# A first full DLRM tower kernel in raw Bass: embedding gathers, a folded two-layer CIN and the top MLP, with hand-placed semaphores over five engines

A Trainium2 kernel in raw Bass, reviewed for correctness before it was run.

## The reference

~~~python
import numpy as np
import jax
import jax.numpy as jnp
def _softmax(x, axis=-1):
    return jax.nn.softmax(x, axis=axis)
def _gelu(x):
    return jax.nn.gelu(x, approximate=True)
def _silu(x):
    return jax.nn.silu(x)
def _sigmoid(x):
    return jax.nn.sigmoid(x)
def _layernorm(x, axis=-1, eps=1e-05):
    m = jnp.mean(x, axis=axis, keepdims=True)
    v = jnp.var(x, axis=axis, keepdims=True)
    return (x - m) / jnp.sqrt(v + eps)
def _scatter_add(tgt, idx, src, axis=0):
    return tgt.at[idx].add(src)
def _segment_sum(src, seg, n):
    return jax.ops.segment_sum(src, seg, n)
kernel_name = 'mk_dlrm_tower_d1_rec_r8_32f0d0'
def setup_inputs(seed: int=0):
    np.random.seed(seed)
    _w = jnp.asarray
    def _rec_inputs():
        import jax
        import jax.numpy as jnp
        _tk = jax.random.key(seed)
        dense_ctx = jax.random.normal(jax.random.fold_in(_tk, 190), (512, 16), jnp.float32)
        ids = jnp.stack([jax.random.randint(jax.random.fold_in(_tk, 200 + f), (512,), 0, v, jnp.int32) for f, v in enumerate([1250, 1250, 1000, 1000, 1000, 12500, 12500, 1250, 12500, 1000, 1000, 125000, 125000, 1250, 12500, 12500, 12500, 1000, 125000, 125000, 125000, 12500, 12500, 1000, 125000, 12500])], axis=1)
        tbl_0 = 0.05 * jax.random.normal(jax.random.fold_in(_tk, 500 + 0), (1250, 32), jnp.float32)
        tbl_1 = 0.05 * jax.random.normal(jax.random.fold_in(_tk, 500 + 1), (1250, 32), jnp.float32)
        tbl_2 = 0.05 * jax.random.normal(jax.random.fold_in(_tk, 500 + 2), (1000, 32), jnp.float32)
        tbl_3 = 0.05 * jax.random.normal(jax.random.fold_in(_tk, 500 + 3), (1000, 32), jnp.float32)
        tbl_4 = 0.05 * jax.random.normal(jax.random.fold_in(_tk, 500 + 4), (1000, 32), jnp.float32)
        tbl_5 = 0.05 * jax.random.normal(jax.random.fold_in(_tk, 500 + 5), (12500, 32), jnp.float32)
        tbl_6 = 0.05 * jax.random.normal(jax.random.fold_in(_tk, 500 + 6), (12500, 32), jnp.float32)
        tbl_7 = 0.05 * jax.random.normal(jax.random.fold_in(_tk, 500 + 7), (1250, 32), jnp.float32)
        tbl_8 = 0.05 * jax.random.normal(jax.random.fold_in(_tk, 500 + 8), (12500, 32), jnp.float32)
        tbl_9 = 0.05 * jax.random.normal(jax.random.fold_in(_tk, 500 + 9), (1000, 32), jnp.float32)
        tbl_10 = 0.05 * jax.random.normal(jax.random.fold_in(_tk, 500 + 10), (1000, 32), jnp.float32)
        tbl_11 = 0.05 * jax.random.normal(jax.random.fold_in(_tk, 500 + 11), (125000, 32), jnp.float32)
        tbl_12 = 0.05 * jax.random.normal(jax.random.fold_in(_tk, 500 + 12), (125000, 32), jnp.float32)
        tbl_13 = 0.05 * jax.random.normal(jax.random.fold_in(_tk, 500 + 13), (1250, 32), jnp.float32)
        tbl_14 = 0.05 * jax.random.normal(jax.random.fold_in(_tk, 500 + 14), (12500, 32), jnp.float32)
        tbl_15 = 0.05 * jax.random.normal(jax.random.fold_in(_tk, 500 + 15), (12500, 32), jnp.float32)
        tbl_16 = 0.05 * jax.random.normal(jax.random.fold_in(_tk, 500 + 16), (12500, 32), jnp.float32)
        tbl_17 = 0.05 * jax.random.normal(jax.random.fold_in(_tk, 500 + 17), (1000, 32), jnp.float32)
        tbl_18 = 0.05 * jax.random.normal(jax.random.fold_in(_tk, 500 + 18), (125000, 32), jnp.float32)
        tbl_19 = 0.05 * jax.random.normal(jax.random.fold_in(_tk, 500 + 19), (125000, 32), jnp.float32)
        tbl_20 = 0.05 * jax.random.normal(jax.random.fold_in(_tk, 500 + 20), (125000, 32), jnp.float32)
        tbl_21 = 0.05 * jax.random.normal(jax.random.fold_in(_tk, 500 + 21), (12500, 32), jnp.float32)
        tbl_22 = 0.05 * jax.random.normal(jax.random.fold_in(_tk, 500 + 22), (12500, 32), jnp.float32)
        tbl_23 = 0.05 * jax.random.normal(jax.random.fold_in(_tk, 500 + 23), (1000, 32), jnp.float32)
        tbl_24 = 0.05 * jax.random.normal(jax.random.fold_in(_tk, 500 + 24), (125000, 32), jnp.float32)
        tbl_25 = 0.05 * jax.random.normal(jax.random.fold_in(_tk, 500 + 25), (12500, 32), jnp.float32)
        _rk = jax.random.fold_in(_tk, 7)
        W_top1 = 0.0606339 * jax.random.normal(jax.random.fold_in(_tk, 801), (272, 512), jnp.float32)
        W_top2 = 0.0441942 * jax.random.normal(jax.random.fold_in(_tk, 802), (512, 256), jnp.float32)
        W_top3 = 0.0625 * jax.random.normal(jax.random.fold_in(_tk, 803), (256, 1), jnp.float32)
        b_top1 = jnp.zeros((512,), jnp.float32)
        b_top2 = jnp.zeros((256,), jnp.float32)
        return (dense_ctx, ids, tbl_0, tbl_1, tbl_2, tbl_3, tbl_4, tbl_5, tbl_6, tbl_7, tbl_8, tbl_9, tbl_10, tbl_11, tbl_12, tbl_13, tbl_14, tbl_15, tbl_16, tbl_17, tbl_18, tbl_19, tbl_20, tbl_21, tbl_22, tbl_23, tbl_24, tbl_25, W_top1, b_top1, W_top2, b_top2, W_top3)
    dense_ctx, ids, tbl_0, tbl_1, tbl_2, tbl_3, tbl_4, tbl_5, tbl_6, tbl_7, tbl_8, tbl_9, tbl_10, tbl_11, tbl_12, tbl_13, tbl_14, tbl_15, tbl_16, tbl_17, tbl_18, tbl_19, tbl_20, tbl_21, tbl_22, tbl_23, tbl_24, tbl_25, W_top1, b_top1, W_top2, b_top2, W_top3 = _rec_inputs()
    def _L0_rec_setup():
        import jax, jax.numpy as jnp
        import numpy as np
        M_FIELDS = 26
        H1 = 128
        H2 = 128
        BATCH = 256
        EMB_K = 32
        def _cin_layer(x_prev, x0, W, b):
            return jnp.einsum('bik,bjk,hij->bhk', x_prev, x0, W) + b[None, :, None]
        key = jax.random.key(seed)
        k0, k1, k2, k3, k4 = jax.random.split(key, 5)
        inputs = jax.random.normal(k0, (BATCH, M_FIELDS, EMB_K), dtype=jnp.float32)
        W1 = jax.random.normal(k1, (H1, M_FIELDS, M_FIELDS), dtype=jnp.float32) * 0.05
        b1 = jax.random.normal(k2, (H1,), dtype=jnp.float32) * 0.05
        W2 = jax.random.normal(k3, (H2, H1, M_FIELDS), dtype=jnp.float32) * 0.05
        b2 = jax.random.normal(k4, (H2,), dtype=jnp.float32) * 0.05
        return {'inputs': inputs, 'W1': W1, 'b1': b1, 'W2': W2, 'b2': b2}
    _L0_rec_all = _L0_rec_setup()
    _L0_rec_in = {k: v for k, v in _L0_rec_all.items() if k in ('W1', 'b1', 'W2', 'b2')}
    del _L0_rec_all
    return {'dense_ctx': dense_ctx, 'ids': ids, 'tbl_0': tbl_0, 'tbl_1': tbl_1, 'tbl_2': tbl_2, 'tbl_3': tbl_3, 'tbl_4': tbl_4, 'tbl_5': tbl_5, 'tbl_6': tbl_6, 'tbl_7': tbl_7, 'tbl_8': tbl_8, 'tbl_9': tbl_9, 'tbl_10': tbl_10, 'tbl_11': tbl_11, 'tbl_12': tbl_12, 'tbl_13': tbl_13, 'tbl_14': tbl_14, 'tbl_15': tbl_15, 'tbl_16': tbl_16, 'tbl_17': tbl_17, 'tbl_18': tbl_18, 'tbl_19': tbl_19, 'tbl_20': tbl_20, 'tbl_21': tbl_21, 'tbl_22': tbl_22, 'tbl_23': tbl_23, 'tbl_24': tbl_24, 'tbl_25': tbl_25, 'W_top1': W_top1, 'b_top1': b_top1, 'W_top2': W_top2, 'b_top2': b_top2, 'W_top3': W_top3, 'L0_rec_W1': _L0_rec_in['W1'], 'L0_rec_b1': _L0_rec_in['b1'], 'L0_rec_W2': _L0_rec_in['W2'], 'L0_rec_b2': _L0_rec_in['b2']}
def reference(dense_ctx, ids, tbl_0, tbl_1, tbl_2, tbl_3, tbl_4, tbl_5, tbl_6, tbl_7, tbl_8, tbl_9, tbl_10, tbl_11, tbl_12, tbl_13, tbl_14, tbl_15, tbl_16, tbl_17, tbl_18, tbl_19, tbl_20, tbl_21, tbl_22, tbl_23, tbl_24, tbl_25, W_top1, b_top1, W_top2, b_top2, W_top3, L0_rec_W1, L0_rec_b1, L0_rec_W2, L0_rec_b2):
    import jax
    import jax.numpy as jnp
    def _L0_rec_ref(inputs, W1, b1, W2, b2):
        import jax, jax.numpy as jnp
        import numpy as np
        M_FIELDS = 26
        H1 = 128
        H2 = 128
        BATCH = 256
        EMB_K = 32
        def _cin_layer(x_prev, x0, W, b):
            return jnp.einsum('bik,bjk,hij->bhk', x_prev, x0, W) + b[None, :, None]
        x1 = _cin_layer(inputs, inputs, W1, b1)
        x2 = _cin_layer(x1, inputs, W2, b2)
        res = jnp.concatenate([x1, x2], axis=1)
        return jnp.sum(res, axis=-1)
    e = jnp.stack([tbl_0[ids[:, 0]], tbl_1[ids[:, 1]], tbl_2[ids[:, 2]], tbl_3[ids[:, 3]], tbl_4[ids[:, 4]], tbl_5[ids[:, 5]], tbl_6[ids[:, 6]], tbl_7[ids[:, 7]], tbl_8[ids[:, 8]], tbl_9[ids[:, 9]], tbl_10[ids[:, 10]], tbl_11[ids[:, 11]], tbl_12[ids[:, 12]], tbl_13[ids[:, 13]], tbl_14[ids[:, 14]], tbl_15[ids[:, 15]], tbl_16[ids[:, 16]], tbl_17[ids[:, 17]], tbl_18[ids[:, 18]], tbl_19[ids[:, 19]], tbl_20[ids[:, 20]], tbl_21[ids[:, 21]], tbl_22[ids[:, 22]], tbl_23[ids[:, 23]], tbl_24[ids[:, 24]], tbl_25[ids[:, 25]]], axis=1)
    z = _L0_rec_ref(e, L0_rec_W1, L0_rec_b1, L0_rec_W2, L0_rec_b2)
    z = z.reshape(z.shape[0], -1)
    h = jnp.concatenate([z, dense_ctx], axis=1)
    h = jnp.maximum(h @ W_top1 + b_top1, 0.0)
    h = jnp.maximum(h @ W_top2 + b_top2, 0.0)
    y = h @ W_top3
    return y
_drawn_inputs = setup_inputs
def setup_inputs(seed=0):
    import zlib
    import numpy as np
    out = dict(_drawn_inputs(seed))
    spreads = {'b_top1': (0.0, 0.8), 'b_top2': (0.0, 0.8)}
    factors = {'tbl_0': 8.0,
     'tbl_1': 8.0,
     'tbl_2': 8.0,
     'tbl_3': 8.0,
     'tbl_4': 8.0,
     'tbl_5': 8.0,
     'tbl_6': 8.0,
     'tbl_7': 8.0,
     'tbl_8': 8.0,
     'tbl_9': 8.0,
     'tbl_10': 8.0,
     'tbl_11': 8.0,
     'tbl_12': 8.0,
     'tbl_13': 8.0,
     'tbl_14': 8.0,
     'tbl_15': 8.0,
     'tbl_16': 8.0,
     'tbl_17': 8.0,
     'tbl_18': 8.0,
     'tbl_19': 8.0,
     'tbl_20': 8.0,
     'tbl_21': 7.526,
     'tbl_22': 8.0,
     'tbl_23': 8.0,
     'tbl_24': 8.0,
     'tbl_25': 8.0,
     'L0_rec_W1': 8.0,
     'L0_rec_W2': 3.983,
     'dense_ctx': 6.003}
    for name, (base, spread) in spreads.items():
        noise = np.random.default_rng([zlib.crc32(name.encode()), seed]).standard_normal(out[name].shape)
        drawn = base * np.exp(spread * noise) if base else spread * noise
        out[name] = jnp.asarray(drawn.astype(out[name].dtype))
    for name, factor in factors.items():
        out[name] = (out[name] * factor).astype(out[name].dtype)
    return out
~~~

## The kernel

A first version; none has passed the check yet.

The kernel gathers 26 embeddings per sample, turns them so that (quarter, k) lies on the partitions, and forms all products e_i·e_j with i ≤ j. It multiplies these against a block-diagonal copy of the embeddings, which gives the sums over k of e_i·e_j·e_l. W1, b1 and W2 are folded once into a symmetric weight over triples i ≤ j ≤ l, so both CIN layers become accumulating matmuls over 45 slices. The top MLP of one block of 128 samples is interleaved with the sums of the next block, and semaphores order the engines.

~~~python
from contextlib import ExitStack
import concourse.bass as bass
from concourse import mybir
F32 = mybir.dt.float32
I32 = mybir.dt.int32
ALU = mybir.AluOpType
ACT = mybir.ActivationFunctionType
P = 128
QUARTERS = 4
ROWS = P // QUARTERS
def tri(j):
    return j * (j + 1) // 2
def chunks_of_pairs(fields):
    cuts, j0, room = [], 0, P - 1
    for j in range(fields + 1):
        if j == fields or tri(j + 1) - tri(j0) > room:
            cuts.append((j0, j))
            j0, room = j, P
    return cuts
def dlrm_tower(nc, dense, ids, tables, W_top1, b_top1, W_top2, b_top2, W_top3, W1, b1, W2, b2, out):
    BATCH, ND = dense.shape
    NF = ids.shape[1]
    K = tables[0].shape[1]
    H = W1.shape[0]
    H1, H2 = W_top2.shape
    BLOCKS = BATCH // P
    assert H == P and K == P // QUARTERS and BATCH % P == 0 and H1 % P == 0 and H2 % P == 0
    M1, M2 = H1 // P, H2 // P
    HALF = NF // 2
    CH = chunks_of_pairs(NF)
    assert len(CH) == 3
    NCH = len(CH)
    PAIRS = [tri(b) - tri(a) + (c == 0) for c, (a, b) in enumerate(CH)]
    CONST = PAIRS[0] - 1
    LS = [NF + 1 - a for a, _ in CH]
    LOFF = [sum(LS[:c]) for c in range(NCH)]
    WIDE = [n * QUARTERS for n in LS]
    PER = [4, 8, 8]
    assert all(n * w <= 512 for n, w in zip(PER, WIDE))
    GROUPS = [ROWS // n for n in PER]
    GOFF = [sum(GROUPS[:c]) for c in range(NCH)]
    NG = sum(GROUPS)
    RING = 4
    PARTS = [0, NF // 3, 2 * NF // 3, NF]
    CUTS = [0, HALF, NF - 3, NF]
    LOW = HALF * HALF
    FW = LOW + (NF - HALF) * NF + 1
    def pos(a, b):
        return a * HALF + b if a < HALF else LOW + (a - HALF) * NF + b
    with ExitStack() as ctx:
        def sb(name, shape, dt=F32):
            return ctx.enter_context(nc.sbuf_tensor(name, shape, dt))
        def bank(name):
            return ctx.enter_context(nc.psum_tensor(name, [P, 512], F32))
        def sem(name):
            return ctx.enter_context(nc.semaphore(name))
        idx = sb("idx", [P, BLOCKS, NF], I32)
        idx_now = sb("idx_now", [P, NF], I32)
        emb = sb("emb", [P, NF, K])
        embT = sb("embT", [P, ROWS, NF])
        diag = sb("diag", [P, ROWS, NF + 1, QUARTERS])
        pairs = [sb(f"pairs{c}", [P, ROWS, PAIRS[c]]) for c in range(NCH)]
        T = sb("T", [P, sum(LS), P])
        w1_nat = sb("w1_nat", [P, NF, NF])
        w1f = sb("w1f", [P, FW])
        F = sb("F", [P, NF, FW])
        room_a = sb("room_a", [P, sum(LS) * P])
        w2_nat = room_a[:, 0:H * NF].rearrange("p (i l) -> p i l", l=NF)
        w12 = room_a[:, :].rearrange("p (l h) -> p l h", h=P)
        TRI = sum(PAIRS[c] * LS[c] for c in range(NCH))
        room_b = sb("room_b", [P, max(TRI, NF * H)])
        w2t = room_b[:, 0:NF * H].rearrange("p (l h) -> p l h", h=H)
        toff = [sum(PAIRS[d] * LS[d] for d in range(c)) for c in range(NCH)]
        w12t = [room_b[:, toff[c]:toff[c] + PAIRS[c] * LS[c]].rearrange("p (l n) -> p l n", n=PAIRS[c])
                for c in range(NCH)]
        top1 = sb("top1", [P, 2, H1])
        top1d = sb("top1d", [ND + 1, H1])
        top2 = sb("top2", [P, M1, H2])
        top3 = sb("top3", [P, M2])
        b2_sb = sb("b2_sb", [P, 1])
        kb2 = sb("kb2", [P, 1])
        bt2 = sb("bt2", [P, M2])
        dense_nat = sb("dense_nat", [P, BLOCKS, ND + 1])
        denseT = sb("denseT", [ND + 1, BLOCKS, P])
        ident = sb("ident", [P, P])
        z = sb("z", [P, 2, P])
        h1 = sb("h1", [P, M1, P])
        h2 = sb("h2", [P, M2, P])
        y = sb("y", [1, P])
        ring = [bank(f"ring{n}") for n in range(RING)]
        z_ps = bank("z_ps")
        h1_ps = bank("h1_ps")
        h2_ps = bank("h2_ps")
        turn_ps = bank("turn_ps")
        y_ps = h2_ps[0:1, M2 * P:(M2 + 1) * P]
        s_ids = sem("s_ids")
        s_w1 = sem("s_w1")
        s_w2 = sem("s_w2")
        s_dense = sem("s_dense")
        s_top = sem("s_top")
        s_ident0 = sem("s_ident0")
        s_ident = sem("s_ident")
        s_idx = sem("s_idx")
        s_emb = [sem(f"s_emb{f}") for f in range(NF)]
        s_room = sem("s_room")
        s_set = sem("s_set")
        s_w1f0 = sem("s_w1f0")
        s_w1f = sem("s_w1f")
        s_turned = sem("s_turned")
        s_pairs = sem("s_pairs")
        s_fold = sem("s_fold")
        s_w12t = sem("s_w12t")
        s_kb2 = sem("s_kb2")
        s_diag = sem("s_diag")
        s_dT_ps = sem("s_dT_ps")
        s_dT = sem("s_dT")
        s_w2t_ps = sem("s_w2t_ps")
        s_w2t = sem("s_w2t")
        s_F_ps = sem("s_F_ps")
        s_F = sem("s_F")
        s_w12_ps = sem("s_w12_ps")
        s_w12 = sem("s_w12")
        s_T_ps = sem("s_T_ps")
        s_T = sem("s_T")
        s_z_ps = sem("s_z_ps")
        s_z = sem("s_z")
        s_h1_ps = sem("s_h1_ps")
        s_h1 = sem("s_h1")
        s_h2_ps = sem("s_h2_ps")
        s_h2 = sem("s_h2")
        s_y_ps = sem("s_y_ps")
        s_y = sem("s_y")
        s_out = sem("s_out")
        W12_BATCHES = [(c, range(n, min(n + 4, LS[c]))) for c in range(NCH) for n in range(0, LS[c], 4)]
        W2_BATCHES = [range(n, min(n + 4, NF)) for n in range(0, NF, 4)]
        NTOP = 7
        block = ctx.enter_context(nc.Block())
        @block.sync
        def _(sp):
            sp.dma_start(idx[:, :, :], ids.rearrange("(q p) f -> p q f", p=P)).then_inc(s_ids, 16)
            sp.dma_start(w1_nat[:, :, :], W1).then_inc(s_w1, 16)
            sp.dma_start(w1f[:, FW - 1:FW], b1.rearrange("(p o) -> p o", o=1)).then_inc(s_w1, 16)
            sp.dma_start(room_a[0:P // 2, 0:H * NF], W2.rearrange("h i l -> h (i l)")[0:P // 2, :]).then_inc(s_w2, 16)
            sp.dma_start(dense_nat[:, :, 0:ND], dense.rearrange("(q p) d -> p q d", p=P)).then_inc(s_dense, 16)
            sp.dma_start(top1[:, :, :], W_top1[0:2 * P, :].rearrange("(c p) n -> p c n", p=P)).then_inc(s_top, 16)
            sp.dma_start(top1d[0:ND, :], W_top1[2 * P:2 * P + ND, :]).then_inc(s_top, 16)
            sp.dma_start(top1d[ND:ND + 1, :], b_top1.rearrange("(o n) -> o n", o=1)).then_inc(s_top, 16)
            sp.dma_start(top2[:, :, :], W_top2.rearrange("(c p) n -> p c n", p=P)).then_inc(s_top, 16)
            sp.dma_start(b2_sb[:, :], b2.rearrange("(p o) -> p o", o=1)).then_inc(s_top, 16)
            with nc.allow_non_contiguous_dma(reason="a few hundred words"):
                sp.dma_start(bt2[:, :], b_top2.rearrange("(c p) -> p c", p=P)).then_inc(s_top, 16)
                sp.dma_start(top3[:, :], W_top3.rearrange("(c p) o -> p (c o)", p=P)).then_inc(s_top, 16)
            with nc.sync.Fori(0, BLOCKS) as b:
                sp.wait_ge(s_y, b + 1)
                sp.dma_start(out[bass.ds(b * P, P), :].rearrange("p o -> o p"), y[:, :]).then_inc(s_out, 16)
            sp.wait_ge(s_out, 16 * BLOCKS)
        @block.gpsimd
        def _(pool):
            nc.gpsimd.memset(ident[:, :], 0.0).then_inc(s_ident0, 1)
            pool.wait_ge(s_ident0, 1)
            nc.gpsimd.affine_select(out=ident[:, :], in_=ident[:, :], compare_op=ALU.not_equal, fill=1.0, base=0,
                                    pattern=[[-1, P]], channel_multiplier=1).then_inc(s_ident, 1)
            pool.wait_ge(s_ids, 16)
            def gathers(b, later):
                for part in range(len(PARTS) - 1):
                    f0, f1 = PARTS[part], PARTS[part + 1]
                    if later:
                        pool.wait_ge(s_turned, b * NF - NF + f1)
                        pool.sem_inc(s_room, 1)
                    ids_now = (idx[:, bass.ds(b, 1), f0:f1].rearrange("p o f -> p (o f)") if later
                               else idx[:, b, f0:f1])
                    nc.gpsimd.tensor_copy(idx_now[:, f0:f1], ids_now).then_inc(s_idx, 1)
                    pool.wait_ge(s_idx, b * (len(PARTS) - 1) + part + 1)
                    if later:
                        pool.sem_inc(s_room, 1)
                    for f in range(f0, f1):
                        nc.gpsimd.indirect_dma_start(emb[:, f, :], None, tables[f],
                                                     bass.IndirectOffsetOnAxis(ap=idx_now[:, f:f + 1], axis=0)
                                                     ).then_inc(s_emb[f], 16)
            gathers(0, False)
            with nc.gpsimd.Fori(1, BLOCKS) as b:
                gathers(b, True)
        @block.scalar
        def _(act):
            act.dma_start(room_a[P // 2:P, 0:H * NF], W2.rearrange("h i l -> h (i l)")[P // 2:P, :]).then_inc(s_w2, 16)
            act.wait_ge(s_dT_ps, 1)
            nc.scalar.copy(denseT[:, :, :].rearrange("p b (r q) -> p b q r", q=QUARTERS),
                           h1_ps[0:ND + 1, :].rearrange("p (b q r) -> p b q r", b=BLOCKS, q=QUARTERS)).then_inc(s_dT, 1)
            for n, batch in enumerate(W2_BATCHES):
                act.wait_ge(s_w2t_ps, n + 1)
                nc.scalar.copy(w2t[:, batch[0]:batch[-1] + 1, :],
                               ring[n % 2][:, 0:len(batch) * P].rearrange("p (l h) -> p l h", h=P)).then_inc(s_w2t, 1)
            for c in range(NF):
                act.wait_ge(s_F_ps, c + 1)
                nc.scalar.copy(F[:, c, :], ring[2 + c % 2][:, 0:FW]).then_inc(s_F, 1)
            act.wait_ge(s_top, 16 * NTOP)
            nc.scalar.mul(kb2[:, :], b2_sb[:, :], float(K)).then_inc(s_kb2, 1)
            def spread(b):
                for part in range(len(CUTS) - 1):
                    f0, f1 = CUTS[part], CUTS[part + 1]
                    act.wait_ge(s_turned, NF * b + f1)
                    for q in range(QUARTERS):
                        quarter = slice(q * ROWS, (q + 1) * ROWS)
                        last = nc.scalar.copy(diag[quarter, :, f0:f1, q], embT[quarter, :, f0:f1])
                    last.then_inc(s_diag, 1)
            def keep_T(b, c):
                for g in range(GROUPS[c]):
                    n = GOFF[c] + g
                    act.wait_ge(s_T_ps, NG * b + n + 1)
                    src = ring[n % RING][0:PAIRS[c], 0:PER[c] * WIDE[c]].rearrange(
                        "p (r l q) -> p l r q", r=PER[c], q=QUARTERS)
                    dst = T[0:PAIRS[c], LOFF[c]:LOFF[c] + LS[c],
                            g * PER[c] * QUARTERS:(g + 1) * PER[c] * QUARTERS].rearrange(
                        "p l (r q) -> p l r q", q=QUARTERS)
                    nc.scalar.copy(dst, src).then_inc(s_T, 1)
            def keep_z(b):
                act.wait_ge(s_z_ps, b + 1)
                nc.scalar.copy(z[:, 0, :], z_ps[:, 0:P])
                nc.scalar.activation(z[:, 1, :], z_ps[:, P:2 * P], ACT.Identity, bias=kb2[:, 0:1]).then_inc(s_z, 1)
            def relu1(b):
                act.wait_ge(s_h1_ps, b + 1)
                nc.scalar.activation(h1[:, :, :], h1_ps[:, 0:M1 * P].rearrange("p (m n) -> p m n", n=P),
                                     ACT.Relu).then_inc(s_h1, 1)
            def relu2(b):
                act.wait_ge(s_h2_ps, b + 1)
                for m in range(M2):
                    last = nc.scalar.activation(h2[:, m, :], h2_ps[:, m * P:(m + 1) * P], ACT.Relu, bias=bt2[:, m:m + 1])
                last.then_inc(s_h2, 1)
            def keep_y(b, later=True):
                act.wait_ge(s_y_ps, b + 1)
                if later:
                    act.wait_ge(s_out, 16 * b)
                nc.scalar.copy(y[:, :].rearrange("p (q r) -> p r q", q=QUARTERS),
                               y_ps.rearrange("p (r q) -> p r q", q=QUARTERS)).then_inc(s_y, 1)
            act.wait_ge(s_set, 1)
            spread(0)
            for c in range(NCH):
                keep_T(0, c)
            for n, (c, ls) in enumerate(W12_BATCHES):
                act.wait_ge(s_w12_ps, n + 1)
                nc.scalar.copy(w12[0:PAIRS[c], LOFF[c] + ls[0]:LOFF[c] + ls[-1] + 1, :],
                               (turn_ps if n % 2 else h1_ps)[0:PAIRS[c], 0:len(ls) * P].rearrange(
                                   "p (l h) -> p l h", h=P)).then_inc(s_w12, 1)
            act.wait_ge(s_kb2, 1)
            keep_z(0)
            spread(1)
            keep_T(1, 0)
            relu1(0)
            keep_T(1, 1)
            relu2(0)
            keep_T(1, 2)
            keep_y(0, False)
            with nc.scalar.Fori(1, BLOCKS - 1) as b:
                keep_z(b)
                spread(b + 1)
                keep_T(b + 1, 0)
                relu1(b)
                keep_T(b + 1, 1)
                relu2(b)
                keep_T(b + 1, 2)
                keep_y(b)
            keep_z(BLOCKS - 1)
            relu1(BLOCKS - 1)
            relu2(BLOCKS - 1)
            keep_y(BLOCKS - 1)
        @block.vector
        def _(dve):
            nc.vector.memset(diag[:, :, :, :], 0.0)
            nc.vector.memset(dense_nat[:, :, ND:ND + 1], 1.0)
            nc.vector.memset(pairs[0][:, :, CONST:CONST + 1], 1.0).then_inc(s_set, 1)
            dve.wait_ge(s_set, 1)
            for q in range(QUARTERS):
                last = nc.vector.memset(diag[q * ROWS:(q + 1) * ROWS, :, NF, q], 1.0)
            last.then_inc(s_set, 1)
            dve.wait_ge(s_w1, 32)
            low = w1f[:, 0:LOW].rearrange("p (a b) -> p a b", b=HALF)
            high = w1f[:, LOW:FW - 1].rearrange("p (a b) -> p a b", b=NF)
            turned = w1_nat[:, :, :].rearrange("p a b -> p b a")
            nc.vector.tensor_tensor(low, w1_nat[:, 0:HALF, 0:HALF], turned[:, 0:HALF, 0:HALF], ALU.add)
            nc.vector.tensor_tensor(high, w1_nat[:, HALF:NF, :], turned[:, HALF:NF, :], ALU.add).then_inc(s_w1f0, 1)
            flat = w1_nat[:, :, :].rearrange("p a b -> p (a b)")
            dve.wait_ge(s_w1f0, 1)
            nc.vector.tensor_copy(w1f[:, 0:LOW:HALF + 1], flat[:, 0:HALF * (NF + 1) - NF:NF + 1])
            nc.vector.tensor_copy(w1f[:, LOW + HALF:FW - 1:NF + 1],
                                  flat[:, HALF * (NF + 1):NF * NF:NF + 1]).then_inc(s_w1f, 1)
            def turn(b, f):
                dve.wait_ge(s_emb[f], 16 * (b + 1))
                nc.vector.transpose(embT[:, :, f], emb[:, f, :]).then_inc(s_turned, 1)
            def multiply(b, j):
                c = [n for n in range(NCH) if CH[n][0] <= j < CH[n][1]][0]
                at = tri(j) - tri(CH[c][0])
                dve.wait_ge(s_turned, NF * b + j + 1)
                last = nc.vector.tensor_tensor(pairs[c][:, :, at:at + j + 1], embT[:, :, 0:j + 1],
                                               embT[:, :, j:j + 1].to_broadcast([P, ROWS, j + 1]), ALU.mult)
                if j == CH[c][1] - 1:
                    last.then_inc(s_pairs, 1)
            def products(b, later):
                if later:
                    dve.wait_ge(s_pairs, NCH * b)
                for f in range(NF + 1):
                    if f < NF:
                        if later and f in CUTS:
                            dve.wait_ge(s_diag, 3 * b - 2 + CUTS.index(f))
                        turn(b, f)
                    if f > 0:
                        for c in range(NCH):
                            if later and f - 1 == CH[c][0]:
                                dve.wait_ge(s_T_ps, NG * b - NG + GOFF[c] + GROUPS[c])
                        multiply(b, f - 1)
            products(0, False)
            dve.wait_ge(s_F, NF)
            for c in range(NCH):
                for j in range(*CH[c]):
                    j0 = CH[c][0]
                    at = tri(j) - tri(j0)
                    w = w12t[c]
                    if j > j0:
                        nc.vector.memset(w[:, 0:j - j0, at:at + j + 1], 0.0)
                    nc.vector.tensor_copy(w[:, j - j0:NF - j0, at + j:at + j + 1], F[:, j:NF, pos(j, j):pos(j, j) + 1])
                    nc.vector.tensor_copy(w[:, NF - j0, at:at + j + 1], w1f[:, pos(j, 0):pos(j, j) + 1])
                    for l0, l1 in ((j, HALF), (max(j, HALF), NF)):
                        if j > 0 and l0 < l1:
                            step = pos(l0 + 1, 0) - pos(l0, 0) if l1 - l0 > 1 else 1
                            nc.vector.tensor_tensor(
                                w[:, l0 - j0:l1 - j0, at:at + j], F[:, l0:l1, pos(j, 0):pos(j, j)],
                                F[:, 0:j, pos(l0, j):pos(l1 - 1, j) + 1:step].rearrange("p i l -> p l i"), ALU.add)
            nc.vector.tensor_copy(w12t[0][:, 0:NF, CONST:CONST + 1], F[:, :, FW - 1:FW])
            nc.vector.tensor_copy(w12t[0][:, NF, CONST:CONST + 1], w1f[:, FW - 1:FW]).then_inc(s_fold, 1)
            dve.wait_ge(s_fold, 1)
            for c in range(NCH):
                for j in range(*CH[c]):
                    j0 = CH[c][0]
                    at = tri(j) - tri(j0)
                    w = w12t[c]
                    for l0, l1 in ((j + 1, HALF), (max(j + 1, HALF), NF)):
                        if l0 < l1:
                            step = NF if l0 >= HALF else HALF
                            rows = F[:, j, pos(l0, 0):pos(l1 - 1, 0) + step].rearrange("p (l i) -> p l i", i=step)
                            part = w[:, l0 - j0:l1 - j0, at:at + j + 1]
                            last = nc.vector.tensor_tensor(part, part, rows[:, :, 0:j + 1], ALU.add)
            last.then_inc(s_w12t, 1)
            with nc.vector.Fori(1, BLOCKS) as b:
                products(b, True)
        @block.tensor
        def _(pe):
            pe.wait_ge(s_ident, 1)
            pe.wait_ge(s_dense, 16)
            pe.wait_ge(s_set, 1)
            for b in range(BLOCKS):
                last = nc.tensor.transpose(h1_ps[0:ND + 1, b * P:(b + 1) * P], dense_nat[:, b, :], ident[:, :])
            last.then_inc(s_dT_ps, 1)
            pe.wait_ge(s_w2, 32)
            for n, batch in enumerate(W2_BATCHES):
                if n >= 2:
                    pe.wait_ge(s_w2t, n - 1)
                for l in batch:
                    last = nc.tensor.transpose(ring[n % 2][:, (l - batch[0]) * P:(l - batch[0] + 1) * P],
                                               w2_nat[:, :, l], ident[:, :])
                last.then_inc(s_w2t_ps, 1)
            pe.wait_ge(s_w1f, 1)
            for c in range(NF):
                pe.wait_ge(s_w2t, c // 4 + 1)
                if c >= 2:
                    pe.wait_ge(s_F, c - 1)
                nc.tensor.matmul(ring[2 + c % 2][:, 0:FW], w2t[:, c, :], w1f[:, :],
                                 start=True, stop=True).then_inc(s_F_ps, 1)
            def sums(b, c, first=False):
                pe.wait_ge(s_pairs, NCH * b + c + 1)
                if c == 0:
                    pe.wait_ge(s_diag, (len(CUTS) - 1) * (b + 1))
                for g in range(GROUPS[c]):
                    n = GOFF[c] + g
                    if not first or n >= RING:
                        pe.wait_ge(s_T, NG * b + n - RING + 1)
                    for i in range(PER[c]):
                        r = g * PER[c] + i
                        last = nc.tensor.matmul(
                            ring[n % RING][0:PAIRS[c], i * WIDE[c]:(i + 1) * WIDE[c]], pairs[c][:, r, :],
                            diag[:, r, CH[c][0]:NF + 1, :], start=True, stop=True)
                    last.then_inc(s_T_ps, 1)
            def weigh(b):
                for c in range(NCH):
                    pe.wait_ge(s_T, NG * b + GOFF[c] + GROUPS[c])
                    n = PAIRS[c]
                    at = LOFF[c] + LS[c] - 1
                    nc.tensor.matmul(z_ps[:, 0:P], w12[0:n, at, :], T[0:n, at, :], start=(c == 0), stop=(c == NCH - 1))
                for c in range(NCH):
                    n = PAIRS[c]
                    for at in range(LOFF[c], LOFF[c] + LS[c] - 1):
                        last = nc.tensor.matmul(z_ps[:, P:2 * P], w12[0:n, at, :], T[0:n, at, :],
                                                start=(at == 0), stop=(at == sum(LS) - 2))
                last.then_inc(s_z_ps, 1)
            def layer1(b, dense_block):
                pe.wait_ge(s_z, b + 1)
                for m in range(M1):
                    o = h1_ps[:, m * P:(m + 1) * P]
                    cols = slice(m * P, (m + 1) * P)
                    nc.tensor.matmul(o, top1d[:, cols], dense_block, start=True, stop=False)
                    nc.tensor.matmul(o, top1[:, 0, cols], z[:, 0, :], start=False, stop=False)
                    last = nc.tensor.matmul(o, top1[:, 1, cols], z[:, 1, :], start=False, stop=True)
                last.then_inc(s_h1_ps, 1)
            def layer2(b):
                pe.wait_ge(s_h1, b + 1)
                for m in range(M2):
                    for c in range(M1):
                        last = nc.tensor.matmul(h2_ps[:, m * P:(m + 1) * P], top2[:, c, m * P:(m + 1) * P], h1[:, c, :],
                                                start=(c == 0), stop=(c == M1 - 1))
                last.then_inc(s_h2_ps, 1)
            def layer3(b):
                pe.wait_ge(s_h2, b + 1)
                for m in range(M2):
                    last = nc.tensor.matmul(y_ps, top3[:, m:m + 1], h2[:, m, :], start=(m == 0), stop=(m == M2 - 1))
                last.then_inc(s_y_ps, 1)
            pe.wait_ge(s_F, NF)
            pe.wait_ge(s_set, 2)
            for c in range(NCH):
                sums(0, c, True)
            pe.wait_ge(s_w12t, 1)
            pe.wait_ge(s_dT, 1)
            for n, (c, ls) in enumerate(W12_BATCHES):
                if n >= 2:
                    pe.wait_ge(s_w12, n - 1)
                for i, l in enumerate(ls):
                    last = nc.tensor.transpose((turn_ps if n % 2 else h1_ps)[0:PAIRS[c], i * P:(i + 1) * P],
                                               w12t[c][:, l, :], ident[:, :])
                last.then_inc(s_w12_ps, 1)
            pe.wait_ge(s_w12, len(W12_BATCHES))
            pe.wait_ge(s_top, 16 * NTOP)
            with nc.tensor.Fori(0, BLOCKS - 1) as b:
                weigh(b)
                sums(b + 1, 0)
                layer1(b, denseT[:, bass.ds(b, 1), :].rearrange("p o n -> p (o n)"))
                sums(b + 1, 1)
                layer2(b)
                sums(b + 1, 2)
                layer3(b)
            weigh(BLOCKS - 1)
            layer1(BLOCKS - 1, denseT[:, BLOCKS - 1, :])
            layer2(BLOCKS - 1)
            layer3(BLOCKS - 1)
def kernel(**inputs):
    import numpy as np
    import concourse.bacc as bacc
    from concourse.bass_utils import run_bass_kernel_spmd as run
    nc = bacc.Bacc("TRN2", target_bir_lowering=False, num_devices=1)
    arrays, aps = {}, {}
    for name, value in inputs.items():
        a = np.ascontiguousarray(value)
        arrays[f"in_{name}"] = a
        aps[name] = nc.dram_tensor(f"in_{name}", a.shape, mybir.dt.from_np(a.dtype), kind="ExternalInput").ap()
    batch, fields = aps["ids"].shape
    out = nc.dram_tensor("out_y", (batch, 1), F32, kind="ExternalOutput").ap()
    dlrm_tower(nc, aps["dense_ctx"], aps["ids"], [aps[f"tbl_{f}"] for f in range(fields)],
               aps["W_top1"], aps["b_top1"], aps["W_top2"], aps["b_top2"], aps["W_top3"],
               aps["L0_rec_W1"], aps["L0_rec_b1"], aps["L0_rec_W2"], aps["L0_rec_b2"], out)
    return run(nc, [arrays], core_ids=[0]).results[0]["out_y"]
~~~

## The check

The check is the build for the chip, then a run in the instruction-level simulator with its race detector on. The run must end, and the outputs must be finite and agree with the reference within bounds. The ways it can end:

A. it passes
B. a data race: two accesses to the same memory (SBUF, PSUM or DRAM) that nothing orders, a PSUM bank conflict among them
C. a semaphore race: a wait that different increments can meet, or an increment or clear that is not ordered with a wait and can change what the wait sees
D. deadlock or hang: instructions wait on each other for ever, whether the build finds the cycle, the simulator stops, or the run times out
E. NaN or inf turns up in an output or on the way
F. wrong values: finite, but they differ from the reference by more than the check allows
G. a read of memory that was never written or still holds another tile's data, or an access out of bounds
H. the build refuses the kernel: no space, an operand or instruction that the hardware rules do not allow, or a check of the builder such as low-precision accumulation
I. the chip stops the program with an error

## The review, before the run

**Sizes.** With NF=26 the chunks are (0,15), (15,21), (21,26). This gives `PAIRS`=[121,111,120], `LS`=[27,12,6], `WIDE`=[108,48,24], `GROUPS`=[8,4,4], NG=16 and FW=508. Every matmul output stays inside one bank (432, 384, 192 and 508 words). SBUF comes to 208,684 bytes per partition, against about 212,992 usable by the Trainium skill's SBUF page: tight, but it fits. Eight PSUM banks and 63 semaphores are used.

**Folding.** For i<j<l the first pass writes F[l,(j,i)] + F[i,(l,j)], and the second adds F[j,(l,i)]. For i=j<l the result is F[l,(j,j)] + F[j,(l,j)]. For i<j=l the second pass skips l=j, which is right. Slots with l<j are zeroed, and the CONST row and the l=NF column are filled, so all of `w12t` is written. The strided slices check out: `w1f[:, 0:LOW:HALF + 1]` has 13 elements, as does its `flat` source, and the last row slice ends at 507. `dve.wait_ge(s_fold, 1)` separates the two passes.

**Sample order.** T columns are (r q). `denseT` is permuted the same way, and `keep_y` undoes it with `"p (q r) -> p r q"`.

**Reuse of `emb`, `idx_now`.** Gather b waits `s_turned` ≥ (b−1)·26+f1. That implies the old gather had landed (`s_emb[f]`) and had been read. Each field has its own semaphore, so two gathers never share one in flight.

**`embT`.** `dve.wait_ge(s_pairs, NCH * b)` covers the multiplies. `s_diag` ≥ 3b−2, 3b−1, 3b at f=0, 13, 23 matches the three parts of `spread(b-1)`.

**`pairs`.** The first write of chunk c waits `s_T_ps` ≥ 16(b−1)+GOFF+GROUPS, which is the end of `sums(b-1, c)`.

**`diag`.** `spread(b+1)` follows `keep_T(b, 2)`, whose last wait proves that PE has finished block b. The column of ones touches other bytes, and PE waits `s_set` ≥ 2.

**Ring.** Group N waits `s_T` ≥ N−3, so the copy of group N−4 is done. NG is divisible by 4, so the rotation continues across blocks. In block 0, groups below 4 follow `s_F` ≥ 26.

**`T`, `z_ps`, `h1_ps`, `h2_ps`.** ACT rewrites T only after `keep_z(b)` waited for `weigh(b)`. `weigh(b+1)` follows `layer1(b)`, which waited `s_z`. `layer2(b+1)` waits `s_h1`, issued after `keep_y(b)`, so the shared bank of `y_ps` is safe. `h1_ps` passes from the dense transposes to w12 to `layer1` through `s_dT` and `s_w12` ≥ 12.

**Accumulation.** Groups in one bank run one after another. A later `start` clears the written-bits but keeps finished data, as the skill's PSUM page states. The 42-slice loop starts at 0 and stops at 43.

**Room reuse.** `w12t` replaces `w2t` only after `s_F` ≥ 26. `w12` replaces `w2_nat` after the transposes.

**Deadlock.** PE interleaves weigh, sums, layer1, sums, layer2, sums, layer3. ACT follows the same order, and four ring banks allow the lead. In its loop, DVE depends on PE and ACT only for earlier blocks. `s_room` is never waited on, so it cannot block.

**Semaphore totals.** `s_w1` 32, `s_w2` 32 and `s_top` 112 are waited on only at their full sums. `s_out` has one DMA in flight, because `keep_y` waits 16·b.

**Numerics.** Everything is fp32, and z2 is in the tens, so reordering costs little.

**Least trust.** Builder rules deserve the least trust. `idx[:, bass.ds(b, 1), f0:f1].rearrange("p o f -> p (o f)")` and `"(c p) o -> p (c o)"` merge a size-1 dimension whose strides do not chain. `diag[:, r, CH[c][0]:NF + 1, :]` is a 3-D moving operand against a 2-D output. Second comes the race detector: interleaved writes to `diag` and `embT` are disjoint only if bytes are tracked exactly. Increments on the last instruction of a run also rely on in-order completion within an engine. No line shows any of these to be wrong.

A 62%, B 11%, C 3%, D 4%, E 1%, F 6%, G 2%, H 10%, I 1%.

Forecast: A

## The result

The version passed the check.

## Why

The version built, and the simulator run ended with finite, matching outputs and no reported race. No earlier version is shown, and none with a part left out, so what carries the result is read from the code. Every broken variant below is not run.

**PE and ACT in the steady loop.** On PE, a trip runs `weigh(b)`, `sums(b + 1, 0)`, then `layer1`. On ACT it runs `keep_z(b)`, `spread(b + 1)`, `keep_T(b + 1, 0)`, then `relu1(b)`. Chunk 0 has 8 groups on 4 banks. Group 4 waits `pe.wait_ge(s_T, NG * b + n - RING + 1)`, which inside `sums(b + 1, 0)` is 16(b+1)+1. That needs the first copy of `keep_T(b + 1, 0)`, which ACT reaches before `relu1(b)`.

With `relu1(b)` placed ahead of that `keep_T`, PE would stand at group 4. `layer1(b)` comes later in its code. ACT would stand at `act.wait_ge(s_h1_ps, b + 1)`, with the copy later in its own code. PE would wait for that copy while ACT waited for `layer1(b)`: a deadlock.

The later chunks also close. Group 11 needs 8 copies of the block, all made before `relu1(b)`. Group 15 needs 12, all made before `relu2(b)`.

**`embT` rewritten while ACT spreads it.** `spread` adds three to `s_diag` per block. `dve.wait_ge(s_diag, 3 * b - 2 + CUTS.index(f))` asks for 3b−2, 3b−1 and 3b at f = 0, 13 and 23. Each is the count reached when that part of `spread(b-1)` is done. At f = 0, one less would let a transpose write fields ACT is still copying. DVE's own readers are covered by `dve.wait_ge(s_pairs, NCH * b)`.

**`emb` and `idx_now`.** `pool.wait_ge(s_turned, b * NF - NF + f1)` lets Pool reuse a part only after its old rows were transposed. Each transpose waited on its own `s_emb[f]`, so the gathers that read the old indices have also landed. One shared semaphore for the 26 gathers would let different completions meet one wait.

**Shared PSUM banks.** `y_ps` lies in the bank of `h2_ps`. `layer3` starts after `pe.wait_ge(s_h2, b + 1)`. The next `layer2` starts after `s_h1`, which ACT raises after `keep_y(b)`. In `z_ps`, the second group's `start` clears written-bits but not the first half's finished data, as the Trainium skill's PSUM page states. Interleaving the two groups would make the first overwrite its partial sum.

**The folded weight.** For i<j<l the first pass writes F[l,(j,i)] + F[i,(l,j)] and the second adds F[j,(l,i)]. For i=j<l there are two terms; for i<j=l also two, because the second pass starts at j+1. Starting it at j would count a term twice. `dve.wait_ge(s_fold, 1)` orders the two passes.

**Sample order.** T and `denseT` both use (r q) columns, and `keep_y` writes back through `"p (q r) -> p r q"`. Leaving `denseT` in natural order would join the z of nearly every sample to another sample's dense features; in each block samples 0 and 127 alone keep their column.

**Space.** The buffers sum to 208,684 of about 212,992 bytes per partition.

**Not settled.** The run does not show which waits are needed. `s_room` is incremented but no wait names it, so its purpose is not shown. The margin to the numerical bound is not shown either.

## On a chip

No chip run is shown, so speed and the exact fp32 results on the device stay open. The Trainium skill's VectorE page warns that, on silicon, a Vector instruction that directly follows the one whose output it reads can read stale data when no semaphore stands between them. By reading, the code has such waits on `s_turned` and `s_fold`, but no chip run is shown to confirm that they cover every such pair.

## The review in hindsight

The forecast of A was right. The deciding step was the comparison of increments with waits in numbers: 3b−2, 3b−1 and 3b for `s_diag`, 16(b−1) plus the chunk's end for `s_T_ps`, N−3 for the ring, and full sums for the DMA semaphores. Together with the triple-by-triple check of the fold, this supported the low odds given to a race and to wrong values; the hang case was argued with less detail.

The two builder doubts, the size-1 rearranges and the 3-D moving operand, did not stop the build. The detector raised nothing over the interleaved writes to `diag` and `embT`, or over the increments placed on the last instruction of a run.

Some steps were thinner than the rest. "four ring banks allow the lead" was stated without the counts for groups 4, 11 and 15, although the order of ACT against PE is a place where a hang could arise. For the first use of the ring, "groups below 4 follow `s_F` ≥ 26" leaves out that banks 0 and 1 held the W2 transposes. The wait still covers them, because ACT makes its F copies after all its W2 copies; `pe.wait_ge(s_w2t, c // 4 + 1)`, which reaches 7 at c = 24, shows the same. The alternation between `turn_ps` and `h1_ps` was not worked through, and "z2 is in the tens" came without a calculation. None of these changed the outcome.

## What to carry to other kernels

In a hand-synchronised kernel that overlaps one block's tail with the next block's start, write the two engines' instruction orders side by side. Count how many groups the producer can issue before it needs a copy that stands later in the consumer's code. For a buffer rewritten in parts, compute each wait's value from the total the reader will have reached, for the first trip and a general one. Where two accumulation groups that each begin with their own start share a PSUM bank and a quadrant, check that they run one after the other, because a new start clears the written-bits of the whole bank in the quadrants it writes.
